# Word lookup rebuilt around batched one-hot products: PSUM layout, scratch buffers and semaphores of the source-node lookup, and the weighted one-hots that build the word table

A Trainium2 kernel in raw Bass, reviewed for correctness before it was run.

## The reference

~~~python
import numpy as np
import jax
import jax.numpy as jnp
def _softmax(x, axis=-1):
    return jax.nn.softmax(x, axis=axis)
def _gelu(x):
    return jax.nn.gelu(x, approximate=True)
def _silu(x):
    return jax.nn.silu(x)
def _sigmoid(x):
    return jax.nn.sigmoid(x)
def _layernorm(x, axis=-1, eps=1e-05):
    m = jnp.mean(x, axis=axis, keepdims=True)
    v = jnp.var(x, axis=axis, keepdims=True)
    return (x - m) / jnp.sqrt(v + eps)
def _scatter_add(tgt, idx, src, axis=0):
    return tgt.at[idx].add(src)
def _segment_sum(src, seg, n):
    return jax.ops.segment_sum(src, seg, n)
kernel_name = 'mk_gnn_resnorm_d1_gnn_r32_838e1e'
def setup_inputs(seed: int=0):
    np.random.seed(seed)
    _w = jnp.asarray
    def _rec_inputs():
        import jax
        import jax.numpy as jnp
        _gk = jax.random.key(seed)
        x = -0.0008691 + 1 * jax.random.normal(jax.random.fold_in(_gk, 1), (50000, 128), jnp.float32)
        src = jax.random.randint(jax.random.fold_in(_gk, 2), (25000,), 0, 50000, jnp.int32)
        dst = jnp.minimum((50000 * jax.random.uniform(jax.random.fold_in(_gk, 3), (25000,)) ** 2.0).astype(jnp.int32), 49999)
        _o = jnp.argsort(dst, stable=True)
        src = src[_o]
        dst = dst[_o]
        edge_attr_16 = -0.000191324 + 0.999809 * jax.random.normal(jax.random.fold_in(_gk, 11), (25000, 16), jnp.float32)
        return (x, src, dst, edge_attr_16)
    x, src, dst, edge_attr_16 = _rec_inputs()
    def _L0_gnn_setup():
        import jax, jax.numpy as jnp
        import numpy as np
        N_NODES = 10000
        N_EDGES = 10000
        IN_CH = 128
        LAYER = 128
        EDGE_DIM = 16
        def _edge_conv(x, src, dst, edge_attr, W, b, denom):
            msg = jnp.concatenate([x[src], edge_attr], axis=1) @ W + b
            s = jax.ops.segment_sum(msg, dst, num_segments=x.shape[0])
            return s / denom[:, None]
        key = jax.random.key(seed)
        ks = jax.random.split(key, 12)
        def w(k, shp):
            fan_in = shp[0]
            return jax.random.normal(k, shp, dtype=jnp.float32) / jnp.sqrt(jnp.float32(fan_in))
        return {'x': jax.random.normal(ks[0], (N_NODES, IN_CH), dtype=jnp.float32), 'edge_attr': jax.random.normal(ks[1], (N_EDGES, EDGE_DIM), dtype=jnp.float32), 'edge_index': jax.random.randint(ks[2], (2, N_EDGES), 0, N_NODES, dtype=jnp.int32), 'W0': w(ks[3], (IN_CH + EDGE_DIM, LAYER)), 'b0': jnp.zeros((LAYER,), jnp.float32), 'W1': w(ks[4], (LAYER + EDGE_DIM, LAYER)), 'b1': jnp.zeros((LAYER,), jnp.float32), 'W2': w(ks[5], (2 * LAYER + EDGE_DIM, LAYER)), 'b2': jnp.zeros((LAYER,), jnp.float32), 'W3': w(ks[6], (3 * LAYER + EDGE_DIM, LAYER)), 'b3': jnp.zeros((LAYER,), jnp.float32)}
    _L0_gnn_all = _L0_gnn_setup()
    _L0_gnn_in = {k: v for k, v in _L0_gnn_all.items() if k in ('W0', 'b0', 'W1', 'b1', 'W2', 'b2', 'W3', 'b3')}
    del _L0_gnn_all
    return {'x': x, 'src': src, 'dst': dst, 'edge_attr_16': edge_attr_16, 'L0_gnn_W0': _L0_gnn_in['W0'], 'L0_gnn_b0': _L0_gnn_in['b0'], 'L0_gnn_W1': _L0_gnn_in['W1'], 'L0_gnn_b1': _L0_gnn_in['b1'], 'L0_gnn_W2': _L0_gnn_in['W2'], 'L0_gnn_b2': _L0_gnn_in['b2'], 'L0_gnn_W3': _L0_gnn_in['W3'], 'L0_gnn_b3': _L0_gnn_in['b3']}
def reference(x, src, dst, edge_attr_16, L0_gnn_W0, L0_gnn_b0, L0_gnn_W1, L0_gnn_b1, L0_gnn_W2, L0_gnn_b2, L0_gnn_W3, L0_gnn_b3):
    import jax
    import jax.numpy as jnp
    def _L0_gnn_ref(x, edge_attr, edge_index, W0, b0, W1, b1, W2, b2, W3, b3):
        import jax, jax.numpy as jnp
        import numpy as np
        N_NODES = 10000
        N_EDGES = 10000
        IN_CH = 128
        LAYER = 128
        EDGE_DIM = 16
        def _edge_conv(x, src, dst, edge_attr, W, b, denom):
            msg = jnp.concatenate([x[src], edge_attr], axis=1) @ W + b
            s = jax.ops.segment_sum(msg, dst, num_segments=x.shape[0])
            return s / denom[:, None]
        src, dst = (edge_index[0], edge_index[1])
        counts = jax.ops.segment_sum(jnp.ones((src.shape[0],), x.dtype), dst, num_segments=x.shape[0])
        denom = jnp.maximum(counts, 1.0)
        h = _edge_conv(x, src, dst, edge_attr, W0, b0, denom)
        outputs = [h]
        for W, b in ((W1, b1), (W2, b2), (W3, b3)):
            cat = jnp.concatenate(outputs, axis=1)
            z = _edge_conv(cat, src, dst, edge_attr, W, b, denom)
            outputs.append(z)
        return outputs[-1]
    edge_index = jnp.stack([src, dst])
    x = _layernorm(x + _L0_gnn_ref(x, edge_attr_16, edge_index, L0_gnn_W0, L0_gnn_b0, L0_gnn_W1, L0_gnn_b1, L0_gnn_W2, L0_gnn_b2, L0_gnn_W3, L0_gnn_b3), axis=-1)
    return x
_drawn_inputs = setup_inputs
def setup_inputs(seed=0):
    import zlib
    import numpy as np
    out = dict(_drawn_inputs(seed))
    spreads = {'L0_gnn_b0': (0.0, 0.415),
     'L0_gnn_b1': (0.0, 0.477),
     'L0_gnn_b2': (0.0, 0.525),
     'L0_gnn_b3': (0.0, 0.1)}
    factors = {}
    for name, (base, spread) in spreads.items():
        noise = np.random.default_rng([zlib.crc32(name.encode()), seed]).standard_normal(out[name].shape)
        drawn = base * np.exp(spread * noise) if base else spread * noise
        out[name] = jnp.asarray(drawn.astype(out[name].dtype))
    for name, factor in factors.items():
        out[name] = (out[name] * factor).astype(out[name].dtype)
    return out
~~~

## The kernel before

This version passed the check below.

Parts that the change does not touch are left out, as marked.

~~~python
import concourse.bass as bass
from concourse import mybir
from concourse.alu_op_type import AluOpType as ALU
from contextlib import ExitStack
P = 128
N, D, E, DE = 50000, 128, 25000, 16
T = (E + P - 1) // P
HALF = 7
BODY = 2 * HALF
IT = T // BODY
CT = 200
CG = 4
CW = CG * P
CIT = CT // (2 * CG)
NSEG = CT * P
WIN = 512
HI = (N + P - 1) // P
EW = DE + 4
EP = 3 * DE + 4
ES64 = 64
UNITS = T // HALF
EQ = 4
NQ = UNITS // EQ
WORDS = 49
FRONT, LAST = 4, 3
BLOCKS = ((0, 0), (0, 1), (0, 2), (1, 0), (1, 1), (2, 0))
EK = DE + 1
ES = len(BLOCKS) * EK
LR = 13
LCH = N // (P * LR)
LREST = N - LCH * LR * P
RING = 4
ZRING = 2
RUNITS = (0, 60, 66, 70, 76, 90, 110, 130, 160, CT)
LUNITS = (0, 60, 70, 80, 90, 110, 130, 150, 170, T)
SUNITS = (0, 24, 28, 32, 40, 60, 80, 110, 150, CT)
MUNITS = (0, 20, 24, 28, 40, 60, 88, 120, 152, T)
CUNITS = (0, 10, 12, 14, 16, 18, 20, 22, 24, UNITS)
NU = len(RUNITS) - 1
GS = 12
GN, GPK = CT // 2, 6
RB4 = 4
OHG = 6
PAYS = 2
W1 = D + PAYS
MB = 4
LROUND = (None, 2, 2, 8)
LSTAGE = (None, 7, 7)
LLAST = 4
SLOTS = 18
MARKS_AT, LOOK_AT_G, PACK_AT = 4, 11, 25
VISIT = 3
LROWS = 4
NEEDED = 32768.0
def spread_chunks(n, places):
    return [(2 * i + 1) * places // (2 * n) for i in range(n)]
ROUND_UNITS = (None, SUNITS, SUNITS, RUNITS)
LPLACE = [None] + [spread_chunks(n, u[1] // 2) for n, u in zip(LROUND[1:], ROUND_UNITS[1:])]
LNR = LROUND[1]
WRING = 6
LBASE = (None, 0, LNR + LSTAGE[1], LNR + LSTAGE[1] + LROUND[2] + LSTAGE[2])
SBASE = (None, LNR, LNR + LSTAGE[1] + LROUND[2])
LB = 10
LOOK_UNIT, EDGE_UNIT = 6, 13
SPAN = LR * P
XRUN = 16
XPIECES = -(-N // (P * XRUN))
ZROWS = 16
NZ = 2 * IT * P * ZROWS
PADROW = N + 176
SCH = T * P // 4
EARLY = 8
EPS = 1e-5
f32, bf16, f16 = mybir.dt.float32, mybir.dt.bfloat16, mybir.dt.float16
i32, u32 = mybir.dt.int32, mybir.dt.uint32
ACT = mybir.ActivationFunctionType
AX = mybir.AxisListType
# ... lines 78 to 100 left out
def gnn_kernel(nc, x, dst_t, prev_t, src_t, dst_rows, ea, wt, wr, vt, v3, part_of_block, unit_table, out):
    TB = nc.dram_tensor("part_rows", [NSEG + 1, 3 * D], f32).ap()
    TB3 = TB.rearrange("r (f c) -> (r f) c", c=D)
    XZ = nc.dram_tensor("x_and_z_of_nodes", [NZ, 2 * D], f32).ap()
    XZ2 = XZ.rearrange("r (f c) -> (r f) c", c=D)
    XZ3 = XZ.rearrange("r (f c) -> r f c", c=D)
    SEA = nc.dram_tensor("sorted_features", [T * P, DE], f32).ap()
    SLD = nc.dram_tensor("src_low_rows", [T, P], f16).ap()
    LLD = nc.dram_tensor("listed_low_rows", [T, P], f16).ap()
    SDT, SPT, SST = (nc.dram_tensor(f"sorted_{n}_t", [P * (T + 1), 1], i32).ap() for n in ("dst", "prev", "src"))
    with ExitStack() as ctx:
        sb = lambda n, s, d: ctx.enter_context(nc.sbuf_tensor(n, s, d))
        pb = lambda n: ctx.enter_context(nc.psum_tensor(n, [P, 512], f32))
        sem = lambda n: ctx.enter_context(nc.semaphore(n))
        UT = sb("UT", [P, NSEG + 2 * P], f32)
        ECS_ = sb("EC", [P, (CT + 4) * EW], f32)
        EC = ECS_[:, :]
        ECv = EC[:, 0:CT * EW].rearrange("p (c w) -> p c w", w=EW)
        OH = ECS_[:, 0:OHG * 4 * P].rearrange("p (g j w) -> p g j w", g=OHG, j=2)
        G = sb("G", [P, BODY, W1], f32)
        SX = sb("SX", [P, 6 * 4 * D], f32)
        S = SX[:, 0:BODY * P].rearrange("p (j w) -> p j w", w=P)
        listed = lambda a: SX[:, a * CT:(a + 1) * CT]
        LZ = ECS_[:, 0:4 * WRING * D].rearrange("p (j w) -> p j w", w=2 * D)
        US = SX[:, BODY * P:BODY * P + 2 * CW]
        LATE = sb("LATE", [P, CW + 3 * D + 2 * D + 3 * CT], f32)
        ET = LATE[:, 0:CW].bitcast(bf16).rearrange("p (b w) -> p b w", w=CW)
        M = LATE[:, CW:CW + 3 * D]
        WE = LATE[:, CW + 3 * D:CW + 5 * D].bitcast(bf16)
        V6 = LATE[:, CW + 5 * D:CW + 5 * D + 3 * CT].bitcast(bf16).rearrange("p (c w) -> p c w", w=6)
        FAR = US[:, 0:HALF * P].rearrange("p (j w) -> p j w", w=P)
        identx = sb("identx", [P, 2 * P], f32)
        identf = identx[:, 1:P + 1]
        WEM = sb("WEM", [P, 3], f32)
        AC = sb("AC", [P, (CT + HALF + 1) * 6], f32)
        ACv = AC[:, 0:CT * 6].rearrange("p (c w) -> p c w", w=6)
        WEF, WER = AC[:, 0:CW], AC[:, CW:2 * CW]
        ZERO = sb("ZERO", [P, CW], f32)
# ... lines 139 to 178 left out
        AREA = 8584
# ... lines 180 to 191 left out
        TABH, TABL = (listed(13).bitcast(f16)[:, w * CT:(w + 1) * CT] for w in (0, 1))
# ... lines 193 to 200 left out
        list_hi2, list_block2 = nodes, nodec[:, :].bitcast(i32)
        node_u = idx[:, 0:CT].bitcast(u32)
        area = sb("area", [P, AREA], f32)
        at = [0]
# ... lines 205 to 227 left out
            if len(shape) > 1:
                ap = ap.rearrange(f"p ({' '.join(names_)}) -> p {' '.join(names_)}", **dict(zip(names_[1:], shape[1:])))
            return ap
        RX, RZ = in_counts([1, D]), in_counts([D])
        shift, sd, rs = (in_counts([RING, LR]) for _ in range(3))
        dev, stat = in_counts([RING, 4, LR]), in_counts([RING, LR, 6])
        l2_at = [a[:, 0:T].bitcast(u32) for a in (nlo, shi)]
        SA = carve([BODY, 2 * P], bf16, 2)
        EF_START = at[0]
        EF = carve([2, EQ * HALF, DE], f32, 4)
        EB = carve([2, EQ * HALF, EP], bf16, 2)
        WEP = EF.rearrange("p b j w -> p (b j w)")[:, 0:6 * D].bitcast(bf16).rearrange("p (c w) -> p c w", w=4 * D)
        EB_END = at[0]
        LA = carve([2, HALF, P], f16, 2)
        OHW = carve([2, HALF, WORDS + 1], f16, 2)
        WI = carve([5, WORDS], i32, 4)
        WF = carve([3, WORDS], f32, 4)
        TAB = carve([2, WORDS], f16, 2)
        JUNK = LA.rearrange("p b j w -> p (b j w)")[:, 0:BODY * 2 * WORDS].rearrange("p (j w) -> p j w", w=2 * WORDS)
        ZH = ZERO[:, :].bitcast(f16)
        LOOK_AT = at[0]
        SLO = carve([2, HALF * P], f16, 2)
        OS = carve([2, HALF * P], f16, 2)
        LOOK_END = at[0]
        at[0] = LOOK_AT
        SA2 = carve([2, HALF, P], bf16, 2)
        HOT = carve([2, HALF, HALF + 1], bf16, 2)
        V32 = carve([2, HALF, HALF + 1, 6], bf16, 2)
        at[0] = LOOK_END
        ECS = carve([2 * CG, len(BLOCKS), EK], bf16, 2)
        ECR = carve([2 * CG, EK], f32, 4)
        at[0] = LOOK_AT
        SLOF = carve([10 * D + 3 * ES], f32, 4)
        WT, RB, VT = SLOF[:, 0:4 * D], SLOF[:, 4 * D:10 * D], SLOF[:, 10 * D:10 * D + 3 * ES]
        at[0] = 0
        HS3 = carve([2, CG, 4 * D], f32, 4)
        LIST_AT = at[0]
        MLO = carve([3, HALF, P], f16, 2)
        MHI = carve([3, HALF, CT], f16, 2)
        assert at[0] <= LOOK_END
        at[0] = LIST_AT
        OSL = carve([3, HALF * P], f16, 2)
        LJUNK = carve([4, CT], bf16, 2)
        assert at[0] <= LOOK_END
        at[0] = LIST_AT
        CLO = carve([2, HALF, P], bf16, 2)
        CHOT = carve([2, HALF, HALF + 1], bf16, 2)
# ... lines 275 to 277 left out
        XL = carve([RING - 1, LR * D], f32, 4)
        XLS = [XL[:, b, :] for b in range(RING - 1)] + [LATE[:, 0:LR * D]]
        ZL = carve([ZRING, LR * D], f32, 4)
# ... lines 281 to 284 left out
        SJUNK = carve([SCH], bf16, 2)
        SBELOW = carve([P], f32, 4)
        SOWN = carve([P], f32, 4)
        SEF = carve([HALF, DE], f32, 4)
        SACC = carve([T * P // SCH + 2], f32, 4)
        SPOS = carve([3, HALF], u32, 4)
        SPART = carve([4], i32, 4)
        SPAY = carve([2, HALF], i32, 4)
        DB = UT[:, 0:T * P]
        SG = [pb("segp0"), pb("segp1")]
        LP = [pb("lp0"), pb("lp1")]
        TP, XB = pb("tp"), pb("xb")
        HP = [pb("hp0"), pb("hp1")]
        PBANK = HP + SG
        TPB = [TP[:, :].bitcast(bf16)[:, b * CW:(b + 1) * CW] for b in (0, 1)]
        LPS = [LP[b][:, w * 2 * P:w * 2 * P + CT] for b in (0, 1) for w in (0, 1)]
        LOWS = G[:, :, :].rearrange("p j w -> p (j w)")[:, 0:LROWS * HALF * P // 2].bitcast(f16).rearrange("p (b w) -> p b w", w=HALF * P)
        names = (
            "ld_dst ld_prev ld_src ld_w const dve tick pool_tick  pe_tick tick_sp pool_chain "
            "flags_in flags_mm order_known ld_bc ld_sort sort_dve rank_ready sorted "
            "prep_done ut_clear zrow zfill we_ready "
            "far row_built summed "
            "e_split e_built e_mm e_added x_summed src_turned src_copied src_stored ec_ready es_hi es_rest es_mid ecs_full et_mm et_copied "
            "oh_built tab_mm tab_ready os_built look_mm looked a_built a_mm a_added list_ready "
            "p_mm p_act weights_mm weights_in sc_ready cleared "
            "places_known lows_turned lows_copied lows_stored chunks_ready mk_built mk_mm marked tb_ready lk_built lk_mm found2 c2_hot c2_built c2_mm c2_added "
            "at_ready updated final_ready z_added z_made y_var y_sd y_shift y_normed z_put "
            "ln_stat ln_sd shift_ready act_normed rest_in rest_done rest_out link_ln").split()
        s = {n: sem(n) for n in names}
        two = lambda n: [sem(f"{n}{b}") for b in (0, 1)]
        gat = [sem(f"gathered{j}") for j in range(8)]
        row_here = [None] + [[sem(f"row_here{k}_{j}") for j in range(GS // 2)] for k in (1, 2, 3)]
        ones_built, group_summed, first_added, rest_copied = ([None] + [sem(f"{n}{k}") for k in (1, 2, 3)] for n in ("ones_built", "group_summed", "first_added", "rest_copied"))
        scaled = [None] + [sem(f"scaled{k}") for k in (1, 2)]
        final_here = gat[0:WRING]
        final_base = [(32 if j % 4 < 3 else 16) * (UNITS // 2) for j in range(WRING)]
        scat = two("scattered")
        ld_lows = [sem(f"ld_lows{b}") for b in range(LROWS)]
        ld_ea, ld_lo, st_p = (two(n) for n in "ld_ea ld_lo st_p".split())
        ld_xz, st_o = ([sem(f"{n}{q}") for q in range(RING)] for n in ("ld_xz", "st_o"))
        block = ctx.enter_context(nc.Block())
        view = lambda t: t.rearrange("(g j p) c -> g p j c", p=P, j=CG)
        trows = view(TB[1:NSEG + 1, :])
        own_row = lambda b, w: UT[:, b * w:b * w + D]
        own_rows = lambda b, n, w: UT[:, b * w:(b + n) * w].rearrange("p (j w) -> p j w", w=w)[:, :, 0:D]
        own_pay = lambda q: UT[:, 0:T * W1].rearrange("p (b w) -> p b w", w=W1)[:, :, D + q]
        RBANK = SG + HP
        LN_ROWS = LCH * SPAN
# ... lines 333 to 336 left out
        ov = out[0:LN_ROWS, :].rearrange("(g p r) c -> g p (r c)", p=P, r=LR)
        one = lambda ap, g: ap[bass.ds(g, 1)]
        rows4 = lambda ap: ap.rearrange("o p j c -> (o p) j c")
        tile4 = lambda ap: ap.rearrange("p (j c) -> p j c", c=D)
        within = lambda value, most: nc.s_assert_within(value, 0, most, skip_runtime_bounds_check_because="a block or a row within its window, by the masks and the ranks it is packed from")
        def seg_steps(e):
            e.wait_ge(s["ec_ready"], 1)
            return e.value_load(counts[0:1, 0:1], min_val=1, max_val=CIT)
        def list_counts(e, which):
            e.wait_ge(s["list_ready"], 1)
            return [e.value_load(counts[0:1, c:c + 1], min_val=1, max_val=m) for c, m in which]
        UNITS_R, UNITS_L, GROUPS, PAIRS = (1, NU), (2, NU), (4, CT // 2), (5, T // 2)
        UNITS_S, GROUPS_S, UNITS_M, BLOCKS_M = (8, NU), (9, CT // 2), (10, NU), (11, T)
# ... lines 350 to 352 left out
        SCATTERS = HALF * 4 * 16
# ... lines 354 to 357 left out
        def _(e):
# ... lines 359 to 401 left out
            def load_lows(c):
                if c >= 2:
                    e.wait_ge(s["os_built"], c - 1)
                e.dma_start(SLO[:, c % 2, :], SLD[c * HALF:(c + 1) * HALF, :].rearrange("t p -> (t p)").partition_broadcast(P)).then_inc(ld_lo[c % 2], 16)
            e.wait_ge(s["src_copied"], 1)
# ... lines 407 to 421 left out
            for i in range(CIT):
                with e.If(n_fill <= i):
                    for g in (i * 2, i * 2 + 1):
                        e.dma_start(trows[g], ZERO[:, 0:3 * D].unsqueeze(1).to_broadcast([P, CG, 3 * D])).then_inc(s["zfill"], 16)
            n_s = seg_steps(e)
            def store_products(g):
# ... lines 428 to 459 left out
            nested(e, n_s, SLOTS, CIT, step)
            e.wait_ge(s["list_ready"], 1)
            e.sem_inc(s["tick_sp"], 1)
            for b in (0, 1):
# ... lines 464 to 488 left out
        def _(e):
# ... lines 490 to 506 left out
            g.memset(identx[:, :], 0.0)
            g.iota(iotap[:, :], [[0, 1]], base=0, channel_multiplier=1, allow_small_or_imprecise_dtypes=True).then_inc(s["const"], 1)
            e.wait_ge(s["const"], 2)
            g.affine_select(out=tri[:, :], in_=tri[:, :], compare_op=ALU.is_ge, fill=0.0, base=0, pattern=[[1, P]], channel_multiplier=-1)
# ... lines 511 to 630 left out
        def _(e):
# ... lines 632 to 644 left out
            e.wait_ge(s["weights_mm"], 2)
            a.copy(RB[:, 0:2 * D], HP[0][:, 0:2 * D]).then_inc(s["weights_in"], 1)
            e.wait_ge(s["weights_mm"], 3)
            a.copy(M[:, :], TP[:, 0:3 * D]).then_inc(s["weights_in"], 1)
            e.wait_ge(s["weights_mm"], 4)
            a.copy(WEF[0:ES, 0:3 * D], HP[1][0:ES, 0:3 * D]).then_inc(s["weights_in"], 1)
            e.wait_ge(s["prep_done"], 1)
            e.wait_ge(s["ut_clear"], 2)
            e.wait_ge(s["src_turned"], 1)
            a.copy(srct[:, :], HP[0][0:T // 2, 0:2 * P]).then_inc(s["src_copied"], 1)
            def row_ones(u):
                rows = S[:, (u % 2) * HALF:(u % 2 + 1) * HALF, :]
                if u >= 2:
                    e.wait_ge(s["summed"], BODY + (u - 1) * HALF)
                if u:
                    e.wait_ge(s["row_built"], 2 * u)
# ... lines 661 to 667 left out
            def x_out(u):
                for q, lo in ((0, 0), (1, FRONT)):
                    a.load(win[0:1], s0r[0:1, u * HALF + lo:u * HALF + lo + 1])
                    w = a.snap(win[0], min_val=0, max_val=T * P - 1)
                    e.wait_ge(s["summed"], BODY + u * HALF + (FRONT if q == 0 else HALF))
                    if u or q:
                        e.wait_ge(s["x_summed"], 3 * (u * 2 + q))
# ... lines 675 to 679 left out
            def clear_sums(u):
                for q in (0, 1):
                    e.dma_start(zfill[2 * clear_at.index(u) + q], ZERO[:, 0:D].unsqueeze(1).to_broadcast([P, ZROWS, D])).then_inc(s["cleared"], 16)
                    lo = (2 * clear_at.index(u) + q) * P * XRUN
                    if lo < N:
# ... lines 685 to 738 left out
            REST_AT = SBASE[1] + 2
# ... lines 740 to 769 left out
        def _(e):
# ... lines 771 to 822 left out
            def ranks(out, base, before, upto, totals):
# ... lines 824 to 829 left out
                link(v.tensor_scalar(out, out, -1.0, None, ALU.add))
            def loop_steps(total, step, at_, least):
                n = 2 * CG * P
                link(v.tensor_scalar(cf[:, 2:3], total, -0.5, float(n) / step, ALU.add, ALU.mult))
# ... lines 834 to 836 left out
            JUNKF = nlo
# ... lines 838 to 855 left out
            link(v.tensor_tensor(units(xoff)[:, :, FRONT:HALF], units(rela)[:, :, FRONT:HALF], spread(rela, FRONT, LAST), ALU.subtract))
            start = lambda j: units(xoff)[:, :, j]
            for q, js in ((0, (3, 2, 1)), (1, (6, 5))):
                word = xpack[:, q * UNITS:(q + 1) * UNITS]
# ... lines 860 to 892 left out
                    link(v.tensor_scalar(ints[:, et], of, sh, 1, ALU.logical_shift_right, ALU.bitwise_and))
                    link(v.tensor_scalar(floats[:, et], ints[:, et], k, 1.0, ALU.mult, ALU.add))
                    if sh == 1:
                        link(v.tensor_scalar(out, out, 1.0, None, ALU.add))
                    link(v.tensor_tensor(out, out, floats[:, et], ALU.mult))
            floats = nodec
            two_to_bits(bits_src[:, et], dsti[:, et])
            link(v.tensor_tensor(value[:, et], bits_src[:, et], flag[:, et], ALU.mult))
            link(v.tensor_scalar(ints[:, et], dsti[:, et], 3, 127, ALU.logical_shift_right, ALU.bitwise_and))
            link(v.tensor_copy(lod[:, et], ints[:, et]))
            link(v.tensor_scalar(ints[:, et], dsti[:, et], 10, None, ALU.logical_shift_right))
            link(v.tensor_copy(hid[:, et], ints[:, et]))
            def word_ones(c):
                b = c % 2
                if c >= 2:
                    e.wait_ge(s["tab_mm"], c - 1)
                v.tensor_tensor(LA[:, b, :, :], iotah[:, 0:P].unsqueeze(1).to_broadcast([P, HALF, P]),
                                lod[:, c * HALF:(c + 1) * HALF].unsqueeze(2).to_broadcast([P, HALF, P]), ALU.is_equal)
                k = slice(c * HALF, (c + 1) * HALF)
                spread_out = lambda t: t[:, k].unsqueeze(2).to_broadcast([P, HALF, WORDS])
                link(v.tensor_tensor(OHW[:, b, :, 0:WORDS], iota[:, 0:WORDS].unsqueeze(1).to_broadcast([P, HALF, WORDS]), spread_out(hid), ALU.is_equal))
                v.tensor_tensor(OHW[:, b, :, 0:WORDS], OHW[:, b, :, 0:WORDS], spread_out(value), ALU.mult).then_inc(s["oh_built"], 1)
            def edge_split(i):
                e.wait_ge(s["et_mm"], i * 2 + 2)
                of = ECv[:, i * 2 * CG:(i + 1) * 2 * CG, 0:EK]
                v.tensor_copy(ECS[:, :, 0:3, :], of.unsqueeze(2).to_broadcast([P, 2 * CG, 3, EK])).then_inc(s["es_hi"], 1)
                e.wait_ge(s["es_hi"], i + 1)
                v.tensor_tensor(ECR[:, :, :], of, ECS[:, :, 0, :], ALU.subtract).then_inc(s["es_rest"], 1)
                e.wait_ge(s["es_rest"], i + 1)
                v.tensor_copy(ECS[:, :, 3:5, :], ECR[:, :, :].unsqueeze(2).to_broadcast([P, 2 * CG, 2, EK])).then_inc(s["es_mid"], 1)
                e.wait_ge(s["es_mid"], i + 1)
                v.tensor_tensor(ECS[:, :, 5, :], ECR[:, :, :], ECS[:, :, 3, :], ALU.subtract).then_inc(s["ecs_full"], 1)
            for c in range(UNITS):
                word_ones(c)
            e.wait_ge(s["tab_mm"], UNITS)
            word, t1, t2, t3, t4 = (WI[:, q, :] for q in range(5))
            link(v.tensor_copy(word, TP[:, 0:WORDS]))
            def ones_in(out, of, a1, a2):
                link(v.tensor_scalar(a1, of, 1, 0x55, ALU.logical_shift_right, ALU.bitwise_and))
                link(v.tensor_tensor(a1, of, a1, ALU.subtract))
# ... lines 933 to 939 left out
            link(v.tensor_copy(word_count[:, :], t3))
            e.sem_inc(s["oh_built"], 1)
            e.wait_ge(s["tab_mm"], UNITS + 1)
            f1, f2, f3 = (WF[:, q, :] for q in range(3))
            link(v.tensor_copy(f1, TP[:, 2 * P:2 * P + WORDS]))
            link(v.tensor_tensor_scan(f2, f1, f1, 0.0, ALU.add, ALU.bypass))
            link(v.tensor_tensor(f1, f2, f1, ALU.subtract))
            link(v.tensor_tensor(f1, f1, TP[:, P:P + WORDS], ALU.add))
            link(v.tensor_tensor(f1, f1, word_count[:, :], ALU.subtract))
            link(v.tensor_scalar(f1, f1, 256.0, None, ALU.mult))
            link(v.tensor_tensor(f1, f1, word, ALU.add))
            link(v.tensor_scalar(t1, f1, 2048.0, None, ALU.add))
            link(v.tensor_scalar(t2, t1, 12, None, ALU.logical_shift_right))
            link(v.tensor_copy(f2, t2))
            link(v.tensor_scalar(TAB[:, 0, :], f2, 16.0, None, ALU.mult))
            link(v.scalar_tensor_tensor(out=f3, in0=f2, scalar=-4096.0, in1=f1, op0=ALU.mult, op1=ALU.add))
            link(v.tensor_scalar(TAB[:, 1, :], f3, 1.0 / 256.0, None, ALU.mult))
            e.sem_inc(s["tab_ready"], 1)
            link(v.tensor_scalar(ints[:, et], srci[:, et], 10, None, ALU.logical_shift_right))
            link(v.tensor_copy(his[:, et], ints[:, et]))
            def one_hot_src(c):
                b = c % 2
                e.wait_ge(ld_lo[b], 16 * (c // 2 + 1))
                if c >= 2:
                    e.wait_ge(s["look_mm"], c - 1)
                v.tensor_scalar(OS[:, b, :], SLO[:, b, :], iotap[:, 0:1], None, ALU.is_equal).then_inc(s["os_built"], 1)
            def select(c):
                e.wait_ge(s["look_mm"], c + 1)
                for j in range(HALF):
                    k = slice(c * HALF + j, c * HALF + j + 1)
                    bank, at_ = (LP, HP)[c % 2][j // FRONT], (j % FRONT) * 2 * WORDS
                    last = v.scalar_tensor_tensor(out=JUNK[:, (c % 2) * HALF + j, :], in0=iota2[:, :, :].rearrange("p q w -> p (q w)"),
                                                  scalar=his[:, k], in1=bank[:, at_:at_ + 2 * WORDS], op0=ALU.is_equal, op1=ALU.mult, accum_out=idx[:, k])
                last.then_inc(s["looked"], 1)
            one_hot_src(0)
            for c in range(UNITS):
                if c + 1 < UNITS:
                    one_hot_src(c + 1)
                select(c)
            e.wait_ge(s["looked"], UNITS)
            two_to_bits(bits_src[:, et], srci[:, et])
            link(v.tensor_scalar(ints[:, et], idx[:, et], 256.0, None, ALU.mult))
            i1, i2, i3 = dsti[:, et], list_block[:, et], bits_src[:, et]
            present = nodes[:, et]
            link(v.tensor_scalar(i1, ints[:, et], 8, None, ALU.logical_shift_right))
            link(v.tensor_copy(idx[:, et], i1))
            link(v.tensor_scalar(ints[:, et], ints[:, et], 255, None, ALU.bitwise_and))
            link(v.tensor_tensor(i1, ints[:, et], i3, ALU.bitwise_and))
            link(v.tensor_scalar(present, i1, 0.0, None, ALU.is_gt))
            link(v.tensor_scalar(i1, i3, -1.0, None, ALU.add))
            link(v.tensor_tensor(i1, ints[:, et], i1, ALU.bitwise_and))
            ones_in(i1, i1, i2, ints[:, et])
            link(v.tensor_tensor(idx[:, et], idx[:, et], i1, ALU.add))
            link(v.scalar_tensor_tensor(out=idx[:, et], in0=idx[:, et], scalar=1.0, in1=present, op0=ALU.add, op1=ALU.mult))
            v.memset(idx[:, T:CT], 0.0)
            link(v.memset(seg[:, T:CT], 0.0))
            link(v.tensor_scalar(flag[:, et], idx[:, et], 0.0, None, ALU.is_gt))
            e.sem_inc(s["flags_in"], 1)
            for w, arr in ((0, idx), (2, seg)):
                link(v.tensor_scalar(dsti[:, :], arr[:, 0:CT], 1.0 if w else 0.0, None, ALU.add))
                link(v.tensor_scalar(previ[:, :], dsti[:, :], 8, None, ALU.logical_shift_right))
# ... lines 1001 to 1018 left out
            def edge_parts(q):
# ... lines 1020 to 1024 left out
                hi_, mid, lo = (EB[:, b, :, w:w + DE] for w in (0, EW, EW + DE))
                c = slice(q * EQ * HALF, (q + 1) * EQ * HALF)
                v.tensor_copy(EB[:, b, :, DE + 1], nh[:, c])
                v.tensor_copy(EB[:, b, :, DE + 2], nl[:, c])
# ... lines 1029 to 1050 left out
            def list_build(c):
                b = c % 2
                if c >= 2:
                    e.wait_ge(s["a_mm"], c - 1)
                chunk = slice(c * HALF, (c + 1) * HALF)
                v.tensor_tensor(SA2[:, b, :, :], iotah[:, 0:P].unsqueeze(1).to_broadcast([P, HALF, P]),
# ... lines 1057 to 1059 left out
                v.tensor_tensor(V32[:, b, :, :, :], V6[:, chunk, :].unsqueeze(2).to_broadcast([P, HALF, HALF + 1, 6]),
                                HOT[:, b, :, :].unsqueeze(3).to_broadcast([P, HALF, HALF + 1, 6]), ALU.mult).then_inc(s["a_built"], 1)
            def list_add(c):
                v.load(crows[1:2], list_block[0:1, c * HALF:c * HALF + 1])
                at_ = v.snap(crows[1], min_val=0, max_val=CT * 6)
                e.wait_ge(s["a_mm"], c + 1)
                to = AC[:, bass.ds(at_, (HALF + 1) * 6)]
                link(v.tensor_tensor(to, to, HP[c % 2][:, 0:(HALF + 1) * 6], ALU.add))
# ... lines 1068 to 1148 left out
            def look_build(c):
                b = c % LROWS
                e.wait_ge(ld_lows[b], 16 * (c // LROWS + 1))
                if c >= 3:
                    e.wait_ge(s["lk_mm"], ((c - 2) * HALF + 1) // 2)
                v.tensor_scalar(OSL[:, c % 3, :], LOWS[:, b, :], iotap[:, 0:1], None, ALU.is_equal).then_inc(s["lk_built"], 1)
            def look_select(p):
                e.wait_ge(s["lk_mm"], p + 1)
# ... lines 1157 to 1191 left out
            def needed_build(c):
# ... lines 1193 to 1199 left out
                v.tensor_tensor(C48[:, b, :, :, :], V6[:, places_of(c), :].unsqueeze(2).to_broadcast([P, HALF, HALF + 1, 6]),
                                CHOT[:, b, :, :].unsqueeze(3).to_broadcast([P, HALF, HALF + 1, 6]), ALU.mult).then_inc(s["c2_built"], 1)
            def needed_add(c):
                v.load(crows[1:2], list_block2[0:1, c * HALF:c * HALF + 1])
# ... lines 1204 to 1206 left out
                if c:
                    e.wait_ge(s["c2_added"], c)
                v.tensor_tensor(to, to, LP[c % 2][:, 0:48], ALU.add).then_inc(s["c2_added"], 1)
            def lists_done():
                link(v.tensor_scalar(cnt2, cnt2, 1.0, None, ALU.max))
# ... lines 1212 to 1254 left out
            e.wait_ge(s["x_summed"], 6 * UNITS)
            e.wait_ge(s["summed"], T + BODY)
            edge_split(1)
            list_rows(((0, nlo), (2, nhi), (4, node_e)))
# ... lines 1259 to 1279 left out
            LOOKS = HALF * CUNITS[1] // 2
# ... lines 1281 to 1379 left out
            def add_first(k, g, word, n):
# ... lines 1381 to 1384 left out
                if g == 0:
                    v.tensor_copy(UT[:, 0:width], bank[:, 0:width]).then_inc(first_added[k], 1)
                else:
                    e.wait_ge(rest_copied[k], g)
                    to = UT[:, bass.ds(w, width)]
                    v.tensor_tensor(to, to, bank[:, 0:width], ALU.add).then_inc(first_added[k], 1)
                v.tensor_copy(UT[:, bass.ds(w + width, 2 * width)], bank[:, width:3 * width]).then_inc(rest_copied[k], 1)
            LAG = 4
            def round_(k, count, groups):
# ... lines 1394 to 1434 left out
            def scale_rows(k):
                w = W1 if k == 1 else D
                def unit(u):
                    for b in range(MUNITS[u], MUNITS[u + 1], MB):
                        own = own_rows(b, MB, w)
                        v.tensor_tensor(own, own, inv_l2[:, b:b + MB].unsqueeze(2).to_broadcast([P, MB, D]), ALU.mult).then_inc(scaled[k], 1)
                unit(0)
                nested(e, n_m, 1, NU, unit)
# ... lines 1443 to 1504 left out
        def _(e):
# ... lines 1506 to 1513 left out
            t.matmul(LP[1][:, 0:T], ones[:, :], flag[:, 0:T], start=True, stop=True)
            t.matmul(HP[0][:, 0:T], row0[:, :], flag[:, 0:T], start=True, stop=True).then_inc(s["flags_mm"], 1)
            e.wait_ge(s["ld_w"], 16 * 7)
            w0, w1, w2a, w2b = (WT[:, q * D:(q + 1) * D] for q in range(4))
# ... lines 1518 to 1521 left out
            t.matmul(HP[0][:, D:2 * D], w1, RB[:, 4 * D:5 * D], start=True, stop=False)
            t.matmul(HP[0][:, D:2 * D], w2a, RB[:, 5 * D:6 * D], start=False, stop=True).then_inc(s["weights_mm"], 1)
            e.wait_ge(s["weights_in"], 2)
            t.matmul(TP[:, 0:3 * D], w0, RB[:, 0:3 * D], start=True, stop=True).then_inc(s["weights_mm"], 1)
            t.matmul(HP[1][0:ES, 0:3 * D], VT[:, 0:ES], RB[:, 0:3 * D], start=True, stop=False)
            t.matmul(HP[1][0:ES, D:3 * D], VT[:, ES:2 * ES], RB[:, 3 * D:5 * D], start=False, stop=False)
            t.matmul(HP[1][0:ES, 2 * D:3 * D], VT[:, 2 * ES:3 * ES], RB[:, 5 * D:6 * D], start=False, stop=True).then_inc(s["weights_mm"], 1)
            for w in (0, 1):
                last = t.transpose(HP[0][0:T // 2, w * P:(w + 1) * P], src_low[:, w * (T // 2):(w + 1) * (T // 2)], identf)
# ... lines 1531 to 1538 left out
            def row_start(word, j):
                if j == 0:
                    return 0
                bits = 9 * (j - 1)
                return within(t.snap(t.snap(word, min_val=0, max_val=2 ** 27 - 1) >> bits & 511), (FRONT - 1) * P)
            def x_unit(u):
                t.load(xwin, xpack[0:1, u::UNITS])
                for q, lo, hi in ((0, 0, FRONT), (1, FRONT, HALF)):
                    if u:
                        e.wait_ge(s["x_summed"], 3 * (u * 2 - 1 + q))
# ... lines 1549 to 1557 left out
            def edge_chunk(c):
# ... lines 1559 to 1561 left out
                if c >= 2:
                    e.wait_ge(s["e_added"], c - 1)
                t.matmul(LP[b][:, :], ZH[:, 0:P], ZH[:, 0:CW], start=True, stop=False)
                for j in range(HALF):
                    k = block_start(ewin[0], j, ES64)
                    for w in (0, 1):
                        last = t.matmul(LP[b][:, bass.ds(k + w * ES64, EP)], SA[:, b * HALF + j, w * P:(w + 1) * P],
                                        EB[:, q % 2, (c % EQ) * HALF + j, 0:EP], start=False, stop=j == HALF - 1 and w == 1)
                last.then_inc(s["e_mm"], 1)
            def word_sums(c):
                e.wait_ge(s["oh_built"], c + 1)
                for j in range(HALF):
                    last = t.matmul(TP[:, 0:WORDS], LA[:, c % 2, j, :], OHW[:, c % 2, j, 0:WORDS], start=c + j == 0, stop=c == UNITS - 1 and j == HALF - 1)
                last.then_inc(s["tab_mm"], 1)
            def edge_turn(g):
                b = g % 2
                if b == 0:
                    e.wait_ge(s["ecs_full"], g // 2 + 1)
                e.wait_ge(s["et_copied"], g + 2)
                for j in range(CG):
                    last = t.transpose(TPB[b][0:ES, j * P:(j + 1) * P], ECS[:, b * CG + j, :, :].rearrange("p c w -> p (c w)"), ident[:, :])
                last.then_inc(s["et_mm"], 1)
            def look_up(c):
                b = c % 2
                e.wait_ge(s["os_built"], c + 1)
                if c >= 2:
                    e.wait_ge(s["looked"], c - 1)
                for j in range(HALF):
                    bank, at_ = (LP, HP)[b][j // FRONT], (j % FRONT) * 2 * WORDS
                    last = t.matmul(bank[:, at_:at_ + 2 * WORDS], OS[:, b, j * P:(j + 1) * P], TAB[:, :, :].rearrange("p q w -> p (q w)"), start=True, stop=True)
                last.then_inc(s["look_mm"], 1)
            def words_done():
                e.wait_ge(s["oh_built"], UNITS + 1)
                t.matmul(TP[:, P:P + WORDS], tri[:, :], word_count[:, :], start=True, stop=True)
                t.matmul(TP[:, 2 * P:2 * P + WORDS], ones[:, :], word_count[:, :], start=True, stop=True).then_inc(s["tab_mm"], 1)
            def list_chunk(c):
                b = c % 2
                e.wait_ge(s["a_built"], c + 1)
                if c >= 2:
                    e.wait_ge(s["a_added"], c - 1)
                for j in range(HALF):
                    last = t.matmul(HP[b][:, 0:(HALF + 1) * 6], SA2[:, b, j, :], V32[:, b, j, :, :].rearrange("p k w -> p (k w)"), start=j == 0, stop=j == HALF - 1)
                last.then_inc(s["a_mm"], 1)
            for u in range(UNITS):
                x_unit(u)
                if u < LOOK_UNIT:
                    for c in range(u * 5, min(u * 5 + 5, UNITS)):
                        word_sums(c)
                    if u == LOOK_UNIT - 1:
                        words_done()
                        e.wait_ge(s["tab_ready"], 1)
                        e.sem_inc(s["pe_tick"], 1)
                elif u < EDGE_UNIT:
# ... lines 1615 to 1626 left out
            e.wait_ge(s["e_added"], UNITS)
            e.wait_ge(s["a_added"], UNITS)
            e.sem_inc(s["pe_tick"], 1)
            def products(g):
                b = g % 2
                e.wait_ge(s["et_copied"], g + 3)
                for j in range(CG):
                    e.wait_ge(s["p_act"], g * 4 + j + 1)
                    c = slice(j * P, (j + 1) * P)
                    t.matmul(PBANK[j][:, :], ET[:, b, c], WE[:, :], start=True, stop=False)
                    t.matmul(PBANK[j][:, 0:3 * D], UT[:, (g * CG + j) * P:(g * CG + j + 1) * P], M[:, :], start=False, stop=True).then_inc(s["p_mm"], 1)
            edge_turn(0)
            edge_turn(1)
            def dst_before(dst, known):
                e.wait_ge(s["flags_in"], known)
                t.matmul(LP[0][:, 0:CT], identx[:, 0:P], dst, start=True, stop=False)
                t.matmul(LP[0][:, 1:CT], identx[:, P:2 * P], dst[:, 0:CT - 1], start=False, stop=True).then_inc(s["flags_mm"], 1)
            def first_ranks(known):
                e.wait_ge(s["flags_in"], known)
# ... lines 1646 to 1689 left out
            LOOKS = HALF * CUNITS[1] // 2
# ... lines 1691 to 1763 left out
def kernel(x, src, dst, edge_attr_16, L0_gnn_W0, L0_gnn_b0, L0_gnn_W1, L0_gnn_b1, L0_gnn_W2, L0_gnn_b2, L0_gnn_W3, L0_gnn_b3):
# ... lines 1765 to 1780 left out
    vt = np.concatenate([np.tile(v.T, (1, len(BLOCKS))) for v in we[:3]], axis=1)
    v3 = np.tile(we[3], (len(BLOCKS), 1))
# ... lines 1783 to 1789 left out
    unit_table = np.tile(table.astype(np.float32), (P, 1))
# ... lines 1791 to 1794 left out
    args = {k: nc.dram_tensor(k + "_in", v.shape, mybir.dt.from_np(v.dtype), kind="ExternalInput").ap() for k, v in arrays.items()}
    out = nc.dram_tensor("out_rows", (N, D), f32, kind="ExternalOutput").ap()
# ... lines 1797 to 1800 left out
~~~

## The change

The lookup of each source node's word used seven `scalar_tensor_tensor` instructions per unit, each with an accumulated output. Now TensorE adds the high and low table halves in PSUM, so a unit's 7 × 49 sums fit one `LP` bank. VectorE prepares a word one-hot ahead of time in `one_hot_src`, multiplies it against the bank once in `pick`, and reduces one unit later in `gather_words`, so that the wait for the product is hidden. In `word_ones`, the compare and the multiply become one two-scalar `tensor_scalar` per column, without the linked step between them.

~~~diff
--- before.py
+++ after.py
@@ -242,9 +242,10 @@
         OHW = carve([2, HALF, WORDS + 1], f16, 2)
         WI = carve([5, WORDS], i32, 4)
         WF = carve([3, WORDS], f32, 4)
         TAB = carve([2, WORDS], f16, 2)
-        JUNK = LA.rearrange("p b j w -> p (b j w)")[:, 0:BODY * 2 * WORDS].rearrange("p (j w) -> p j w", w=2 * WORDS)
+        PICKED = LA.rearrange("p b j w -> p (b j w)")[:, 0:2 * 2 * HALF * WORDS].bitcast(f32).rearrange("p (b j w) -> p b j w", b=2, w=WORDS)
+        WORD_HOT = OHW[:, :, :, 0:WORDS]
         ZH = ZERO[:, :].bitcast(f16)
         LOOK_AT = at[0]
         SLO = carve([2, HALF * P], f16, 2)
         OS = carve([2, HALF * P], f16, 2)
@@ -304,9 +305,9 @@
             "flags_in flags_mm order_known ld_bc ld_sort sort_dve rank_ready sorted "
             "prep_done ut_clear zrow zfill we_ready "
             "far row_built summed "
             "e_split e_built e_mm e_added x_summed src_turned src_copied src_stored ec_ready es_hi es_rest es_mid ecs_full et_mm et_copied "
-            "oh_built tab_mm tab_ready os_built look_mm looked a_built a_mm a_added list_ready "
+            "oh_built tab_mm tab_ready os_built hot_words look_mm looked words_in a_built a_mm a_added list_ready "
             "p_mm p_act weights_mm weights_in sc_ready cleared "
             "places_known lows_turned lows_copied lows_stored chunks_ready mk_built mk_mm marked tb_ready lk_built lk_mm found2 c2_hot c2_built c2_mm c2_added "
             "at_ready updated final_ready z_added z_made y_var y_sd y_shift y_normed z_put "
             "ln_stat ln_sd shift_ready act_normed rest_in rest_done rest_out link_ln").split()
@@ -907,12 +908,12 @@
                 if c >= 2:
                     e.wait_ge(s["tab_mm"], c - 1)
                 v.tensor_tensor(LA[:, b, :, :], iotah[:, 0:P].unsqueeze(1).to_broadcast([P, HALF, P]),
                                 lod[:, c * HALF:(c + 1) * HALF].unsqueeze(2).to_broadcast([P, HALF, P]), ALU.is_equal)
-                k = slice(c * HALF, (c + 1) * HALF)
-                spread_out = lambda t: t[:, k].unsqueeze(2).to_broadcast([P, HALF, WORDS])
-                link(v.tensor_tensor(OHW[:, b, :, 0:WORDS], iota[:, 0:WORDS].unsqueeze(1).to_broadcast([P, HALF, WORDS]), spread_out(hid), ALU.is_equal))
-                v.tensor_tensor(OHW[:, b, :, 0:WORDS], OHW[:, b, :, 0:WORDS], spread_out(value), ALU.mult).then_inc(s["oh_built"], 1)
+                for j in range(HALF):
+                    k = slice(c * HALF + j, c * HALF + j + 1)
+                    last = v.tensor_scalar(OHW[:, b, j, 0:WORDS], iotah[:, 0:WORDS], hid[:, k], value[:, k], ALU.is_equal, ALU.mult)
+                last.then_inc(s["oh_built"], 1)
             def edge_split(i):
                 e.wait_ge(s["et_mm"], i * 2 + 2)
                 of = ECv[:, i * 2 * CG:(i + 1) * 2 * CG, 0:EK]
                 v.tensor_copy(ECS[:, :, 0:3, :], of.unsqueeze(2).to_broadcast([P, 2 * CG, 3, EK])).then_inc(s["es_hi"], 1)
@@ -962,22 +963,29 @@
                 e.wait_ge(ld_lo[b], 16 * (c // 2 + 1))
                 if c >= 2:
                     e.wait_ge(s["look_mm"], c - 1)
                 v.tensor_scalar(OS[:, b, :], SLO[:, b, :], iotap[:, 0:1], None, ALU.is_equal).then_inc(s["os_built"], 1)
-            def select(c):
+                k = slice(c * HALF, (c + 1) * HALF)
+                v.tensor_tensor(WORD_HOT[:, b, :, :], iotah[:, 0:WORDS].unsqueeze(1).to_broadcast([P, HALF, WORDS]),
+                                his[:, k].unsqueeze(2).to_broadcast([P, HALF, WORDS]), ALU.is_equal).then_inc(s["hot_words"], 1)
+            def pick(c):
+                b = c % 2
                 e.wait_ge(s["look_mm"], c + 1)
-                for j in range(HALF):
-                    k = slice(c * HALF + j, c * HALF + j + 1)
-                    bank, at_ = (LP, HP)[c % 2][j // FRONT], (j % FRONT) * 2 * WORDS
-                    last = v.scalar_tensor_tensor(out=JUNK[:, (c % 2) * HALF + j, :], in0=iota2[:, :, :].rearrange("p q w -> p (q w)"),
-                                                  scalar=his[:, k], in1=bank[:, at_:at_ + 2 * WORDS], op0=ALU.is_equal, op1=ALU.mult, accum_out=idx[:, k])
-                last.then_inc(s["looked"], 1)
+                e.wait_ge(s["hot_words"], c + 1)
+                v.tensor_tensor(PICKED[:, b, :, :], WORD_HOT[:, b, :, :],
+                                LP[b][:, 0:HALF * WORDS].rearrange("p (j w) -> p j w", w=WORDS), ALU.mult).then_inc(s["looked"], 1)
+            def gather_words(c):
+                e.wait_ge(s["looked"], c + 1)
+                v.reduce_sum(idx[:, c * HALF:(c + 1) * HALF], PICKED[:, c % 2, :, :], AX.X).then_inc(s["words_in"], 1)
             one_hot_src(0)
             for c in range(UNITS):
                 if c + 1 < UNITS:
                     one_hot_src(c + 1)
-                select(c)
-            e.wait_ge(s["looked"], UNITS)
+                pick(c)
+                if c:
+                    gather_words(c - 1)
+            gather_words(UNITS - 1)
+            e.wait_ge(s["words_in"], UNITS)
             two_to_bits(bits_src[:, et], srci[:, et])
             link(v.tensor_scalar(ints[:, et], idx[:, et], 256.0, None, ALU.mult))
             i1, i2, i3 = dsti[:, et], list_block[:, et], bits_src[:, et]
             present = nodes[:, et]
@@ -1586,10 +1594,10 @@
                 e.wait_ge(s["os_built"], c + 1)
                 if c >= 2:
                     e.wait_ge(s["looked"], c - 1)
                 for j in range(HALF):
-                    bank, at_ = (LP, HP)[b][j // FRONT], (j % FRONT) * 2 * WORDS
-                    last = t.matmul(bank[:, at_:at_ + 2 * WORDS], OS[:, b, j * P:(j + 1) * P], TAB[:, :, :].rearrange("p q w -> p (q w)"), start=True, stop=True)
+                    for q in (0, 1):
+                        last = t.matmul(LP[b][:, j * WORDS:(j + 1) * WORDS], OS[:, b, j * P:(j + 1) * P], TAB[:, q, :], start=q == 0, stop=q == 1)
                 last.then_inc(s["look_mm"], 1)
             def words_done():
                 e.wait_ge(s["oh_built"], UNITS + 1)
                 t.matmul(TP[:, P:P + WORDS], tri[:, :], word_count[:, :], start=True, stop=True)
~~~

## The check

The check is the build for the chip, then a run in the instruction-level simulator with its race detector on. The run must end, and the outputs must be finite and agree with the reference within bounds. The ways it can end:

A. it passes
B. a data race: two accesses to the same memory (SBUF, PSUM or DRAM) that nothing orders, a PSUM bank conflict among them
C. a semaphore race: a wait that different increments can meet, or an increment or clear that is not ordered with a wait and can change what the wait sees
D. deadlock or hang: instructions wait on each other for ever, whether the build finds the cycle, the simulator stops, or the run times out
E. NaN or inf turns up in an output or on the way
F. wrong values: finite, but they differ from the reference by more than the check allows
G. a read of memory that was never written or still holds another tile's data, or an access out of bounds
H. the build refuses the kernel: no space, an operand or instruction that the hardware rules do not allow, or a check of the builder such as low-precision accumulation
I. the chip stops the program with an error

## The review, before the run

**PSUM.** `look_up(c)` writes `LP[c % 2]`, columns 0 to 342 of 512, and `pick(c)` reads those same columns. Reuse is ordered: `look_up(c)` waits `looked >= c-1`, which is `pick(c-2)`, the previous reader of that bank. Each group is `start=q == 0`, then an accumulating matmul. The Trainium skill's PSUM page says a starting matmul clears bits over the bank, not data. Groups run one after another, so earlier columns survive. PE and VectorE work on opposite banks. Later edge chunks on `LP` need edge features that VectorE builds after the lookup. Safe.

**Numerics.** The high half is at most about 1563 × 16 and the low half is a signed 12-bit integer over 256. Both are exact in f16, and their sum is exact in fp32. `reduce_sum` over one nonzero word is exact.

**Shapes.** `PICKED` takes 2·2·7·49 = 1372 f16 of `LA`'s 1792, which is 686 f32 = 2·7·49. `LA` and `OHW` are free by then, because VectorE has waited `tab_mm >= UNITS`. `pick` has a single PSUM input. Every column that is read has been written.

**word_ones.** The seven `tensor_scalar` writes are disjoint, and the last one increments `oh_built`. The count stays one per unit. The two pointer scalars `hid` and `value` must share a dtype; their declarations are not shown. The earlier comparison against the f32 `iota` suggests f32.

**Progress.** `hot_words`, `looked` and `words_in` each rise once per unit, 28 in all. `pick(c)` needs `look_mm >= c+1`, which needs `os_built >= c+1`; that was issued one iteration earlier. There is no cycle, and none of these semaphores has two producers.

**Read-after-write on VectorE.** `pick` waits `hot_words >= c+1`, `gather_words` waits `looked >= c+1`, and the tail waits `words_in >= UNITS`. All are covered.

**Write-after-read on VectorE.** This is the doubtful area. The issue order is `one_hot_src(c+1)`, `pick(c)`, `gather_words(c-1)`.

- `WORD_HOT[b]`: `one_hot_src(2)` overwrites buffer 0, which `pick(0)` reads. Before that write VectorE has waited only on `ld_lo` and `look_mm >= 1`. `look_mm >= 1` says `look_up(0)` ended, not that `pick(0)` did. The first wait for `looked >= 1` is in `gather_words(0)`, which is issued later. In general the newest product known complete before the write for c is `pick(c-3)`; the write needs `pick(c-2)`.
- `PICKED[b]`: `pick(2)` overwrites buffer 0, which `gather_words(0)` reads. It waits `look_mm >= 3` and `hot_words >= 3`. Both can be met by work issued before `gather_words(0)`. `words_in`, the reduction's own increment, is not waited on until after the loop.

Only queue order separates these pairs. The surrounding code suggests queue order is not enough for the detector. The old `JUNK` used 14 slots, so a rewrite always had a `looked` → `look_up` → `look_mm` chain behind it. `LJUNK` has four slots in the same style. On ScalarE, `row_ones` waits `row_built >= 2 * u`, which looks like a guard on its own scratch `FAR`. Here `looked` fires before the reduction has read `PICKED`, so the old chain no longer covers the last reader.

On silicon, an in-order stream would probably give the right values. If the detector accepts a later write behind an earlier read on one engine, the version passes. Waiting `looked >= c-1` before the `WORD_HOT` write and `words_in >= c-1` before the `PICKED` write would close both.

**Least trusted place:** the two-buffer reuse of `WORD_HOT` and `PICKED`, starting with the `WORD_HOT` write in `one_hot_src(2)`.

A 0.36, B 0.52, C 0.02, D 0.02, E 0.01, F 0.02, G 0.01, H 0.03, I 0.01

Forecast: B

## The result

The version failed with a data race.

~~~text
RaceCondition: Single-core race (core 0)
WRITE(area) without proper synchronization with prior op READ(area) which is DVE instruction #321, but this WRITE is only synchronized with DVE instructions through #318.
Prior Instruction I-8763 : DVE TensorTensor wait:S[hot_words]>=1 out=[dt.float32@area_set+4144:[[8584, 128], [1, 343]]] in=[dt.float16@area_set+10080:[[17168, 128], [50, 7], [1, 49]], dt.float32@lp0_set:[[512, 128], [1, 343]]] op=AluOpType.mult  update:S[looked]++1
Current Instruction I-8767 : DVE TensorTensor out=[dt.float16@area_set+10080:[[17168, 128], [50, 7], [1, 49]]] in=[dt.float16@iotah_set:[[256, 128], [0, 7], [1, 49]], dt.float32@nhi_set+14:[[200, 128], [1, 7], [0, 49]]] op=AluOpType.is_equal  update:S[hot_words]++1
~~~

## The repair

A later version passed the same check. Against the failing version:

~~~diff
--- before.py
+++ after.py
@@ -959,24 +959,28 @@
             link(v.tensor_scalar(ints[:, et], srci[:, et], 10, None, ALU.logical_shift_right))
             link(v.tensor_copy(his[:, et], ints[:, et]))
             def one_hot_src(c):
                 b = c % 2
                 e.wait_ge(ld_lo[b], 16 * (c // 2 + 1))
                 if c >= 2:
                     e.wait_ge(s["look_mm"], c - 1)
                 v.tensor_scalar(OS[:, b, :], SLO[:, b, :], iotap[:, 0:1], None, ALU.is_equal).then_inc(s["os_built"], 1)
                 k = slice(c * HALF, (c + 1) * HALF)
+                if c >= 2:
+                    e.wait_ge(s["looked"], c - 1)
                 v.tensor_tensor(WORD_HOT[:, b, :, :], iotah[:, 0:WORDS].unsqueeze(1).to_broadcast([P, HALF, WORDS]),
                                 his[:, k].unsqueeze(2).to_broadcast([P, HALF, WORDS]), ALU.is_equal).then_inc(s["hot_words"], 1)
             def pick(c):
                 b = c % 2
                 e.wait_ge(s["look_mm"], c + 1)
                 e.wait_ge(s["hot_words"], c + 1)
+                if c >= 2:
+                    e.wait_ge(s["words_in"], c - 1)
                 v.tensor_tensor(PICKED[:, b, :, :], WORD_HOT[:, b, :, :],
                                 LP[b][:, 0:HALF * WORDS].rearrange("p (j w) -> p j w", w=WORDS), ALU.mult).then_inc(s["looked"], 1)
             def gather_words(c):
                 e.wait_ge(s["looked"], c + 1)
                 v.reduce_sum(idx[:, c * HALF:(c + 1) * HALF], PICKED[:, c % 2, :, :], AX.X).then_inc(s["words_in"], 1)
             one_hot_src(0)
             for c in range(UNITS):
                 if c + 1 < UNITS:
                     one_hot_src(c + 1)
~~~

## Which parts matter

Each of these was run through the same check:

- only the part of the repair at lines 968 to 968 (from `v.tensor_tensor(WORD_HOT[:, b, :, :], iotah[:, 0:WORDS].unsqueeze(1).t`) of the failing version: failed with a data race, as before
- only the part of the repair at lines 974 to 974 (from `v.tensor_tensor(PICKED[:, b, :, :], WORD_HOT[:, b, :, :],`) of the failing version: failed with a data race, as before

## Why

The fault is the reuse of two scratch buffers, `WORD_HOT` and `PICKED`, each with two slots. VectorE rewrites a slot without waiting for the VectorE instruction that last read it.

**What the tool names.**
- The prior instruction waits `hot_words>=1`, multiplies from `area_set+10080` and `lp0_set`, and writes `area_set+4144`. That is `pick(0)`.
- The addresses fit. `LA` starts at f32 4144, which is byte 16576, and its 1792 f16 elements end at byte 20160. That is f16 element 10080, slot 0 of `OHW` and so of `WORD_HOT`.
- The current instruction is the `is_equal` compare into the same slot. It reads `nhi_set+14`, and 14 is 2 × `HALF`, so it is the compare of `one_hot_src(2)`. The definition of `his` is left out, but the offset fits.

**Why nothing orders them.** VectorE compute instructions are issued as `OS` and `WORD_HOT` of unit 0, `OS` and `WORD_HOT` of unit 1, `pick(0)`, then `OS` and `WORD_HOT` of unit 2. If each counts one and `pick(0)` is #321, then #318 is the `WORD_HOT` write of unit 0. That matches `only synchronized with DVE instructions through #318`, because the `hot_words` wait inside `pick(0)` proves that write done.

`one_hot_src(2)` waits for `ld_lo` and for `look_mm >= 1`. The second says that `look_up(0)` ended, which traces back only to `os_built >= 1`. No VectorE wait has yet asked for `looked >= 1`. The first VectorE wait to do so is in `gather_words(0)`, issued after `pick(1)`.

For a general unit c ≥ 3, the newest product proved done at that point is `pick(c-3)`, while the slot's last reader is `pick(c-2)`. So the gap recurs on every later trip.

**The second place.** `pick(c)` rewrites the `PICKED` slot that `gather_words(c-2)` reads. Its `look_mm` wait leads through `look_up(c)` to `looked >= c-1`. That proves `pick(c-2)` done, but not the reduction that follows it. Its `hot_words` wait is met by a write issued before that reduction. The reduction's own increment is `words_in`, and in the failing version it is waited on only after the loop.

The old `select` had no such gap. Its `JUNK` and PSUM accesses belonged to one instruction group ending in `looked`. The chain `looked`, `look_up`, `look_mm` therefore covered the rewrite two units later.

**The repair.** `e.wait_ge(s["looked"], c - 1)` before the `WORD_HOT` write waits for exactly `pick(c-2)`. `e.wait_ge(s["words_in"], c - 1)` before the `PICKED` write waits for exactly `gather_words(c-2)`. Both increments come from instructions earlier in VectorE's own stream, so the waits add no cycle. They put a real completion order between reader and rewriter, so they cure the missing order and do not merely hide the report.

Each half alone still failed with a data race, so both are needed. With only the `words_in` wait, the `one_hot_src(2)` write still comes before it has any effect. With only the `looked` wait, `one_hot_src(3)` proves `pick(1)` done, yet `gather_words(0)` was issued after `pick(1)` and stays uncovered when `pick(2)` writes. The messages of those two runs are not printed, so the exact pair reported in each is inferred.

The new `word_ones`, the accumulation of both table halves in `LP[b]` and the size and f32 type of `PICKED` stay as they are in the passing version. The repair did not need to touch them.

## On a chip

Harm on a chip is not shown: both pairs are a read followed by a later overwrite on one engine, and the stale results that the Trainium skill's page "VectorE: DVE Perf Modes" measures are for reads after writes. That page also says one intervening VectorE instruction removed that staleness. Here at least one stands between each pair except the last on `PICKED`: the last trip issues no `one_hot_src`, so `pick(27)` directly follows `gather_words(25)`. No page measures a write after a read on VectorE in this form, so harm is neither shown nor ruled out.

## The review in hindsight

The forecast was right, and the deciding step was the separate pass over write-after-read on VectorE. It stated that "`look_mm >= 1` says `look_up(0)` ended, not that `pick(0)` did", and that the newest product known complete is `pick(c-3)` while the write needs `pick(c-2)`. It named the `WORD_HOT` write in `one_hot_src(2)` as the first place, which is the instruction pair in the tool's message.

It also found the `PICKED` reuse and proposed the two waits that the repair adds, with the same counts. The runs of the two parts bear out that both places were real for the check.

The open point was whether the detector accepts queue order on one engine. The review left that as a chance and leaned on hints such as the old `JUNK` slots, where a rewrite already had a semaphore chain behind it. That was a fair reading of the code, and no real flaw shows in the argument.

## What to carry to other kernels

When one instruction is split into a pipeline of several with small rotating buffers, recompute for each buffer which instruction reads a slot last, and check that a wait before the rewrite proves that reader complete. An older semaphore chain may still cover the first reader or the previous writer and miss a reader that was moved one stage later. Issue order on a single engine did not satisfy this check for a rewrite after a read. A semaphore that is incremented every trip but waited on only after the loop gives no protection to reuse inside the loop.
